# A change to a kernel

A Trainium2 kernel in Tile. Each change is traced through the code before it is run; then its result is given, and at the end why.

## The inputs

From the reference program:

~~~python
kernel_name = 'mk_sandwich_d1_jaxref_r4_2d3a0d'
~~~

The reference program's inputs, by name, type and shape:

~~~text
L0_attn_x: float32 [4, 1024, 512]
L0_attn_Wq: float32 [512, 512]
L0_attn_Wv: float32 [512, 512]
L0_attn_Wo: float32 [512, 512]
L0_attn_Wg: float32 [512, 512]
L0_attn_ln_gamma: float32 [512]
L0_attn_ln_beta: float32 [512]
L0_attn_beta: float32 [16]
L0_ffn_gate_w: float32 [512, 1536]
L0_ffn_up_w: float32 [512, 1536]
L0_ffn_down_w: float32 [1536, 512]
L0_ffn_gate_scale: float32 [1536]
L0_ffn_up_scale: float32 [1536]
L0_ffn_down_scale: float32 [512]
~~~

## The kernel

This version passes the check below. Parts that the changes do not touch are left out, as marked.

~~~python
import math
from contextlib import ExitStack
import concourse.bass as bass
import concourse.tile as tile
from concourse import mybir
from concourse.bass import ds, ts
from concourse.masks import make_identity
from concourse._compat import with_exitstack
F32 = mybir.dt.float32
I32 = mybir.dt.int32
F32R = mybir.dt.float32r
F8 = mybir.dt.float8e4
# ... lines 13 to 38 left out
):
    nc = tc.nc
    NT, D = x.shape
    I = gate_w.shape[1]
    NC = D // P
    NI = I // P
    TB = 512
    NS = TB // P
# ... lines 47 to 49 left out
    const = ctx.enter_context(tc.tile_pool(name="const", bufs=1))
    wpool = ctx.enter_context(tc.tile_pool(name="weights", bufs=1))
    xpool = ctx.enter_context(tc.tile_pool(name="x", bufs=2 * NS))
# ... lines 53 to 55 left out
    dram = ctx.enter_context(tc.tile_pool(name="dram", bufs=2 * NS, space=bass.MemoryType.DRAM))
# ... lines 57 to 68 left out
    def load_x(t, s, queues):
        xt = xpool.tile([P, D], F32, tag="x", name=f"x_{t}_{s}")
        w = D // len(queues)
        for h, queue in enumerate(queues):
            queue.dma_start(xt[:, ts(h, w)], x[ds(t * TB + s * P, P), ts(h, w)])
        return xt
    x_first = [load_x(0, s, [sp, act]) for s in range(NS)]
    def load_const(src, cols, name, queue=None):
        t = const.tile([P, cols], F32, tag=name, name=name)
        (queue or sp).dma_start(t, src)
        return t
    def load_square(src, name):
        w = wpool.tile([P, NC, D], F32, tag=name, name=name)
        v = src.rearrange("(c p) f -> p c f", p=P)
        for h in range(2):
            sp.dma_start(w[:, 2 * h : 2 * h + 2, :], v[:, 2 * h : 2 * h + 2, :])
        return w
    beta_sb = load_const(beta, NC, "beta_sb", act)
    wv_sb = load_square(wvT, "wv_sb")
    wq_sb = load_square(wqT, "wq_sb")
    gate_sb = wpool.tile([P, NC, I], F32R, tag="gate_sb", name="gate_sb")
    up_sb = wpool.tile([P, NC, I], F32R, tag="up_sb", name="up_sb")
    down_sb = wpool.tile([P, NI, D], F32R, tag="down_sb", name="down_sb")
    gate_v = gate_w.rearrange("(c p) f -> p c f", p=P)
    up_v = up_w.rearrange("(c p) f -> p c f", p=P)
    down_v = down_w.rearrange("(c p) f -> p c f", p=P)
    PW = 2 * NC * P
    pieces = []
    for h in range(NI // 2):
# ... lines 98 to 107 stand in the diff
    mean_r = const.tile([P, P], F32R, tag="mean_r", name="mean_r")
    mean_w = mean_r.bitcast(F32)
    dve.memset(mean_w, 1.0 / D)
    eps_sb = const.tile([P, 1], F32, tag="eps_sb", name="eps_sb")
    dve.memset(eps_sb, EPS)
    nhalf = const.tile([P, NS], F32, tag="nhalf", name="nhalf")
    dve.memset(nhalf, -0.5)
    carry = const.tile([P, NC], F32, tag="carry", name="carry")
    over = const.tile([P, len(pieces)], F32, tag="over", name="over")
    total = const.tile([P, 1], F32, tag="total", name="total")
    lam = const.tile([P, NC], F32, tag="lam", name="lam")
    act.activation(lam[:, 0:1], eps_sb, AF.Exp)
    def decay():
        act.activation(lam, beta_sb, AF.Exp, scale=-math.log(2.0))
        dve.tensor_scalar(lam, lam, -1.0, 1.0, ALU.mult, ALU.add)
        dve.tensor_scalar(lam, lam, TINY, 1.0, ALU.max, ALU.min)
    def scratch(n):
        t = big.tile([P, 4, PW], F32, tag=f"x1n{n}", name=f"scr_{n}")
        return [t[:, j, :] for j in range(4)]
    s0, s1 = scratch(0), scratch(1)
    eighths = [s1[3].bitcast(F8)[:, ts(k, PW)] for k in range(2)]
    parts = s0 + s1[:3]
    places = [n if n < 4 else 4 + (n - 4) % 3 for n in range(len(pieces))]
    freed_by = [
        max((m for m in range(n) if places[n] == places[m]), default=None)
        for n in range(len(pieces))
# ... lines 134 to 142 stand in the diff
        for m in range(n + 1, len(pieces)):
            if freed_by[m] == n:
                load_piece(m)
    def round_weights():
        for n in range(len(pieces)):
# ... lines 148 to 154 stand in the diff
                eighth = eighths[n % 2]
# ... lines 156 to 162 stand in the diff
    def rounds(n):
        for _ in range(n):
            next(rounding, None)
    def pass_over():
        dve.reduce_sum(total, over, mybir.AxisListType.X)
        dve.tensor_scalar(total, total, 0.0, None, ALU.mult)
        bits = total.bitcast(I32)
        dve.tensor_scalar(bits, bits, 0x7F800000, None, ALU.bitwise_and)
        column = dram.tile([P, 1], I32, tag="beyond", name="beyond", bufs=1)
        sp.dma_start(column, bits)
        yield
        row = work.tile([P, TB], I32, tag="ret", name="row")[0:1, :P]
        sp.dma_start(row, column.rearrange("p o -> o p"))
        yield
        dve.tensor_reduce(bits[0:1], row, mybir.AxisListType.X, ALU.max)
        sp.dma_start(flag, bits[0:1])
        yield
    passing = pass_over() if flag is not None else iter(())
    def stats(src, mv):
        st = small.tile([P, 6], F32, tag="st", name="st")
        dve.bn_stats(st, src)
        dve.bn_aggr(mv, st)
    def rstd_in_place(var, n):
        pool.tensor_scalar(var, var, EPS, 1.0, ALU.add, ALU.mult)
        pool.tensor_tensor(var, var, nhalf[:, :n], ALU.pow)
    def moments(src):
        mv = small.tile([P, 2], F32, tag="mv", name="mv")
        stats(src, mv)
        rstd_in_place(mv[:, 1:2], 1)
        return mv
    def center_scale(dst, src, mv):
        dve.tensor_scalar(dst, src, mv[:, 0:1], mv[:, 1:2], ALU.subtract, ALU.mult)
# ... lines 195 to 207 left out
    def in_order(bank):
        return bank.rearrange("p (u k) -> p k u", k=2)
    def project(po, w, col, parts, tokens=slice(None)):
        out = po.rearrange("p (g j) -> p g j", j=Q) if len(parts[0].shape) == 4 else po
        for c in range(NC):
            for h, part in enumerate(parts):
# ... lines 214 to 216 left out
                pe.matmul(
                    to, w[:, c, ts(col, P)], row,
                    start=(c == 0 and h == 0), stop=(c == NC - 1 and h == len(parts) - 1),
                )
    homes = {"pa0": ps_a, "pa1": ps_a, "pf": ps_f, "pd0": ps_d, "pd1": ps_d, "pd2": ps_d, "pd3": ps_d}
    pa_turn = [1]
    def ps_tile(name, home="pa"):
# ... lines 224 to 226 left out
        elif home[:2] == "pa":
            pa_turn[0] = int(home[2])
        return homes[home].tile([P, TB], F32, tag=home, name=name)
    def turn(src, name, home="pa"):
        pt = ps_tile(name, home).rearrange("p (c j) -> p c j", c=NC)
        for c in range(NC):
            pe.transpose(pt[:, c, :], src[:, ts(c, P)], ident)
        return pt
    def turn_by_blocks(dst, src, tag, name):
# ... lines 236 to 238 left out
        for b in range(NQ):
            sp.dma_start(
                m[:, b].rearrange("(a i) c j -> i a (c j)", a=NQ),
                t[ts(b, Q)].rearrange("i a c j -> i a (c j)"),
# ... lines 243 to 254 left out
    class Splitter:
# ... lines 256 to 264 left out
        def new_slots(self):
# ... lines 266 to 268 left out
            pairs.append(down_sb[:, NI - 2 : NI, :])
# ... lines 270 to 272 left out
        def copy(self, n):
            k, c = units[n]
            parts = operands.setdefault((k, c), {})
            parts["top"] = dram.tile([P, D], F32, tag=f"top_{k}{c}", name=f"dtop_{k}{c}", bufs=1)
            if k == "o":
                sp.dma_start(parts["top"], woT[ts(c, P), :])
            else:
                src = self.inputs[k].rearrange("(c p) f -> p c f", p=P)[:, :, ts(c, P)]
                sp.dma_start(self.by_chunk(parts["top"]), src)
        def load(self, k):
            w = wpool.tile([P, NC, D], F32R, tag=f"w{k}_sb", name=f"w{k}_units")
            for c in range(NC):
                sp.dma_start(w.bitcast(F32)[:, :, ts(c, P)], self.by_chunk(operands[k, c]["top"]))
            self.raw[k] = w
        def split(self, n):
            k, c = units[n]
            if k == "o":
                w, top = wo_parts["top"].bitcast(F32)[:, c], self.room[n % 2]
                low, diff = wo_parts["low"][:, c], top
            else:
                w, top = self.raw[k].bitcast(F32)[:, :, ts(c, P)], self.by_chunk(self.room[n % 2])
                low, diff = self.slot_of[k, c] = self.slots[len(self.slot_of) % len(self.slots)]
            dve.tensor_scalar(top.bitcast(I32), w.bitcast(I32), TOP_MASK, None, ALU.bitwise_and)
            dve.tensor_tensor(low, w, top, ALU.subtract)
            dve.scalar_tensor_tensor(diff, top, -LOW, low.bitcast(F32), ALU.mult, ALU.add)
            act.activation(low, low.bitcast(F32), AF.Copy, scale=1.0 / LOW)
            self.at_work[n] = {"diff": diff} if k == "o" else {"diff": diff, "low": low}
        def store(self, n):
            k, c = units[n]
            for part, ap in self.at_work.pop(n).items():
                t = dram.tile([P, D], F32, tag=f"{part}_{k}{c}", name=f"d{part}_{k}{c}", bufs=1)
                operands.setdefault((k, c), {})[part] = t
                sp.dma_start(t if k == "o" else self.by_chunk(t), ap if k == "o" else ap.bitcast(F32))
        def part(self, k, c, part):
            if part == "top":
                return self.raw[k][:, :, ts(c, P)]
            return self.slot_of[k, c][("low", "diff").index(part)]
        def keep(self, n):
            k, c = units[n]
            if c == 0:
                room = big.tile([P, 2, NC, D], F32R, tag="x1n0", name="wo_parts")
                wo_parts["top"], wo_parts["low"] = room[:, 0], room[:, 1]
# ... lines 315 to 324 stand in the diff
            for what in self.times.get(when, "").split():
                if what == "r":
                    self.new_room()
                else:
                    do[what[0]](int(what[1:]))
    RING = 4
    fetched, taken, done = [0], [0], [-RING]
    rings = []
    def fetch_weights(count=1):
        done[0] += count
        while fetched[0] < min(done[0] + RING, len(stream)):
            n = fetched[0]
            k, c, part = stream[n]
            if n == 0:
                rings.append(wpool.tile([P, RING, D], F32R, tag="wv_sb", name="w_ring"))
            sp.dma_start(rings[0].bitcast(F32)[:, n % RING], operands[k, c][part])
            fetched[0] += 1
    def next_unit(*what):
        n = taken[0]
        assert stream[n] == what, (stream[n], what)
        taken[0] += 1
        return rings[0][:, n % RING]
    gaps = {
        -2: [("begin", "v", 0)], -1: [("end", "v", 0), ("begin", "v", 1)],
        0: [("end", "v", 1)], 1: [("begin", "v", 2)], 2: [("end", "v", 2), ("begin", "v", 3)],
        3: [("end", "v", 3)], 4: [("begin", "q", 0)], 5: [("end", "q", 0), ("begin", "q", 1)],
        6: [("end", "q", 1)], 7: [("begin", "q", 2)], 8: [("end", "q", 2), ("begin", "q", 3)],
        9: [("end", "q", 3)], 10: [("begin", "g", 0)], 12: [("end", "g", 0)],
        13: [("begin", "g", 1)], 14: [("end", "g", 1)], 15: [("begin", "g", 2)],
        16: [("end", "g", 2)], 17: [("begin", "g", 3)], 18: [("end", "g", 3)],
# ... lines 355 to 359 left out
    class Retention:
# ... lines 361 to 364 left out
        def __init__(self, t, xt=None):
            self.t = t
            self.xt = xt or [load_x(t, s, [sp]) for s in range(NS)]
            self.mv = small.tile([P, NS, 2], F32, tag="mv4", name=f"mv4_{t}", bufs=2)
# ... lines 369 to 376 left out
        def stats(self, s):
            stats(self.xt[s], self.mv[:, s, :])
        def rstd(self, s=None):
            if s is None:
                rstd_in_place(self.mv[:, :, 1], NS)
            else:
                rstd_in_place(self.mv[:, s, 1:2], 1)
        def load_again(self):
            self.xt = [load_x(self.t, s, [sp]) for s in range(NS)]
        def new_xnT(self):
            if self.passes and not self.fast:
                home = down_sb[:, NI // 2 : NI // 2 + NC, :]
                self.xnT = home.rearrange("p a (g c j) -> p (a g) c j", c=NC, j=Q)
                self.low, self.diff = (w[:, :, I // 2 : I // 2 + TB] for w in (gate_sb, up_sb))
            else:
                kind = F32R if self.fast else F32
                self.xnT = big.tile([P, TB // Q, NC, Q], kind, tag="xnT", name=f"xnT_{self.t}")
            self.by_chunk = self.xnT.rearrange("p g c j -> p c g j")
        def shift(self):
            mean, rstd = self.mv[:, :, 0], self.mv[:, :, 1]
            pool.tensor_scalar(mean, mean, -1.0, 1.0, ALU.mult, ALU.mult)
            pool.tensor_tensor(mean, mean, rstd, ALU.mult)
        def norm_x(self, s, shifted=False):
            if self.fast:
                mean, rstd = self.mv[:, s, 0:1], self.mv[:, s, 1:2]
                act.activation(self.xt[s], self.xt[s], AF.Identity, bias=mean, scale=rstd)
                self.x1n[s] = self.xt[s]
                return
            xn = work.tile([P, D], F32, tag="tok", name=f"xn_{self.t}_{s}", bufs=4)
            if shifted:
                mean, rstd = self.mv[:, s, 0:1], self.mv[:, s, 1:2]
                act.activation(xn, self.xt[s], AF.Identity, bias=mean, scale=rstd)
            else:
                center_scale(xn, self.xt[s], self.mv[:, s, :])
            self.x1n[s] = xn
        def turn_x(self, s, home="pa"):
            self.ptx[s] = turn(self.x1n.pop(s), f"ptx_{self.t}_{s}", home)
        def keep_x(self, s, copy=act.copy):
            copy(self.by_chunk[:, :, ts(s, NQ)], self.ptx.pop(s).rearrange("p c (b j) -> p c b j", j=Q))
        def cut_x(self, s):
            x = self.ptx.pop(s)
            self.top[s] = top = work.tile([P, NC, P], F32, tag="tok", name=f"top_{self.t}_{s}", bufs=4)
            dve.tensor_scalar(top.bitcast(I32), x.bitcast(I32), TOP_MASK, None, ALU.bitwise_and)
            act.copy(self.by_chunk[:, :, ts(s, NQ)], top.rearrange("p c (b j) -> p c b j", j=Q))
            dve.tensor_tensor(self.low[:, :, ts(s, P)], x, top, ALU.subtract)
        def part_x(self, s):
            low = self.low[:, :, ts(s, P)].bitcast(F32)
            dve.scalar_tensor_tensor(
                self.diff[:, :, ts(s, P)], low, -1.0 / LOW, self.top.pop(s), ALU.mult, ALU.add
            )
        def flip_x(self, s):
            if s == 0:
                self.m = dram.tile([TB, D], F32, tag="turn_x", name=f"mx_{self.t}", bufs=2)
# ... lines 430 to 438 left out
        def store_x(self, s):
            sp.dma_start(self.m[ts(s, P), :], self.flipped.pop(s))
        def send_x(self, s):
            self.flip_x(s)
            self.store_x(s)
        def fetch_x(self, s=None):
            xnT = self.xnT.bitcast(F32)
            tokens, groups = (slice(None), slice(None)) if s is None else (ts(s, 2 * P), ts(s, 2 * P // Q))
            for a in range(NQ):
                sp.dma_start(
                    xnT[ts(a, Q), groups].rearrange("p g c j -> p g (c j)"),
                    self.m[tokens, ts(a, P)].rearrange("(g i) f -> i g f", i=Q),
                )
        def quarter(self, part, k):
            n = TB // Q // NS
            if part is self.xnT:
                return self.by_chunk[:, :, ts(k, n)]
            return part[:, :, ts(k, P)].rearrange("p c (g j) -> p c g j", j=Q)
        def low_of(self, k):
            if k == 0:
                self.low = wpool.tile([P, NC, TB], F32R, tag="wo_sb" if self.t > FAST else "wq_sb", name=f"low_{self.t}")
            if self.t == FAST and k < 2:
                if k == 0:
                    self.tops = work.tile([P, 2, D], F32, tag="xn", name=f"tops_{self.t}", bufs=1)
                top = self.tops[:, k, :]
            elif self.t > FAST and k == NS - 1:
                top = work.tile([P, 2, D], F32, tag="xn", name=f"top_{self.t}_{k}", bufs=1)[:, 0, :]
            elif k == NS - 2:
                top = work.tile([P, D], F32, tag="rstd", name=f"top_{self.t}_{k}", bufs=1)
            else:
                top = work.tile([P, D], F32, tag="ret", name=f"top_{self.t}_{k}")
            self.top[k] = top = top.rearrange("p (c g j) -> p c g j", c=NC, j=Q)
            x = self.quarter(self.xnT, k)
            dve.tensor_scalar(top.bitcast(I32), x.bitcast(I32), TOP_MASK, None, ALU.bitwise_and)
            dve.tensor_tensor(self.quarter(self.low, k), x.bitcast(F32), top, ALU.subtract)
        def diff_of(self, k):
# ... lines 475 to 477 left out
            dve.scalar_tensor_tensor(
                self.quarter(self.diff, k), low, -1.0 / LOW, self.top.pop(k), ALU.mult, ALU.add
            )
        def pass_of(self, bank, k, c, part):
            if self.fast:
                w = next_unit(k, c, part).rearrange("p (c f) -> p c f", c=NC)
            else:
                w = splitter.part(k, c, part)
# ... lines 486 to 495 left out
        def begin(self, k, c, home):
# ... lines 497 to 499 left out
            act.activation(bank, bank, AF.Copy, scale=1.0 + LOW)
        def end(self, k, c):
            bank = self.bank.pop((k, c))
            self.pass_of(bank, k, c, "diff")
            bank = in_order(bank)
            if k == "v":
# ... lines 506 to 508 left out
                for h in range(2):
                    y = self.y[:, c, ts(h, H)]
                    dve.tensor_tensor_scan(
                        y, lam[:, c : c + 1].to_broadcast([P, H]), bank[:, h], start,
                        ALU.mult, ALU.add,
# ... lines 514 to 516 left out
            elif k == "q":
                y = self.y
                yc = y[:, c, :].rearrange("p (h f) -> p h f", h=2)
                dve.tensor_tensor(yc, bank, yc, ALU.mult)
                if c == 0:
                    self.sum = work.tile([P, TB], F32, tag="rstd", name=f"ysum_{self.t}", bufs=1)
                elif c == 1:
# ... lines 524 to 528 left out
        def gap(self, n):
            for what, k, c in gaps.get(n, ()):
                if what == "end":
                    self.end(k, c)
                else:
                    self.begin(k, c, f"pa{c % 2}")
        def mid(self, c):
# ... lines 536 to 543 left out
        def cut_y(self, *chunks):
            for c in chunks:
# ... lines 546 to 549 left out
                act.copy(self.y_top[c], top)
        def rest_of_y(self):
            self.y_diff = big.tile([P, NC, TB], F32R, tag="y", name=f"y_diff_{self.t}")
            for c in range(NC):
                dve.scalar_tensor_tensor(
                    self.y_diff[:, c, :], self.y_low[:, c, :].bitcast(F32), -1.0 / LOW,
                    self.y_top[c].bitcast(F32), ALU.mult, ALU.add,
# ... lines 557 to 560 left out
        def o_pass(self, part, s):
# ... lines 562 to 568 left out
            for c in range(NC):
# ... lines 570 to 575 left out
                pe.matmul(
                    as_read(self.po[s]), y[c][:, ts(s, P)], in_turn(w),
                    start=part == "top" and c == 0, stop=True, skip_group_check=True,
                )
                if part == "diff" and s == NS - 1:
                    fetch_weights()
            if part == "low":
                act.activation(self.po[s], self.po[s], AF.Copy, scale=1.0 + LOW)
# ... lines 584 to 587 left out
        def scan(self, c):
            self.ret[c] = ret = work.tile([P, TB], F32, tag="ret", name=f"ret_{self.t}_{c}")
            first = (self.t * TB) % seq == 0
            dve.tensor_tensor_scan(
# ... lines 592 to 595 left out
                ALU.mult,
# ... lines 597 to 603 left out
        def y_of(self, c):
            if c == 0:
                self.y = big.tile([P, NC, TB], F32, tag="y", name=f"y_{self.t}")
                self.sum = work.tile([P, TB], F32, tag="rstd", name=f"ysum_{self.t}", bufs=1)
            y = self.y
            dve.tensor_tensor(y[:, c, :], self.pq.pop(c), self.ret.pop(c), ALU.mult)
            if c == 1:
                pool.tensor_tensor(self.sum, y[:, 0, :], y[:, 1, :], ALU.add)
            elif c > 1:
                pool.tensor_tensor(self.sum, self.sum, y[:, c, :], ALU.add)
        def halves(self):
            self.hi, self.lo = (
                work.tile([P, TB], F32R, tag="ret", name=f"half_{self.t}") for _ in range(2)
            )
            act.copy(self.hi, self.sum)
            dve.tensor_tensor(self.lo, self.sum, self.hi, ALU.subtract)
# ... lines 620 to 625 left out
        def mean(self):
            self.mu = ps_tile(f"mu_{self.t}", "pa1" if self.fast else "pa")
            self.average(self.mu)
        def center_y(self):
            y = self.y
            self.sum = work.tile([P, TB], F32, tag="rstd", name=f"sqsum_{self.t}", bufs=1)
            for c in range(NC):
                dve.tensor_tensor(y[:, c, :], y[:, c, :], self.mu, ALU.subtract)
                if c == 0:
                    act.activation(self.sum, y[:, 0, :], AF.Square)
                else:
                    sq = work.tile([P, TB], F32, tag="ret", name=f"sq_{self.t}_{c}")
                    act.activation(sq, y[:, c, :], AF.Square)
                    pool.tensor_tensor(self.sum, self.sum, sq, ALU.add)
# ... lines 640 to 648 left out
        def rstd_y(self):
            dve.reciprocal(self.column, self.column)
            self.sum = work.tile([P, TB], F32, tag="rstd", name=f"rstd_{self.t}", bufs=1)
# ... lines 652 to 655 left out
        def gate(self, c, home="pa"):
            self.pg[c] = ps_tile(f"pg_{self.t}_{c}", home)
            project(self.pg[c], wg_sb, c, [self.by_chunk])
        def silu(self, c):
            home = big if c == 3 else work
            tag, bufs = ("fuse", 3) if home is big else ("sg", 3)
            self.g[c] = home.tile([P, TB], F32, tag=tag, name=f"g_{self.t}_{c}", bufs=bufs)
            act.activation(self.g[c], self.pg.pop(c), AF.Silu)
        def g_of(self, c, home="pa"):
            self.gate(c, home)
            self.silu(c)
        def scale_y(self, c):
            y = self.y
            dve.scalar_tensor_tensor(
                y[:, c, :], y[:, c, :], gamma_sb[:, c : c + 1], self.sum, ALU.mult, ALU.mult
            )
        def gate_y(self, c):
            y = self.y[:, c, :]
            if self.passes:
                g = self.mid(c)
            else:
                g = self.g.pop(c)
            dve.scalar_tensor_tensor(y, y, lnb_sb[:, c : c + 1], g, ALU.add, ALU.mult)
# ... lines 679 to 681 left out
        def o(self, s, home="pa"):
            self.po[s] = ps_tile(f"po_{self.t}_{s}", home)
            for c in range(NC):
                pe.matmul(
                    self.po[s], self.y[:, c, ts(s, P)], wo_sb[:, c, :],
# ... lines 687 to 690 left out
        def x1_of(self, s):
# ... lines 692 to 694 left out
            if self.fast:
                to, po = to.rearrange("p (k u) -> p k u", k=2), in_order(po)
# ... lines 697 to 714 left out
        def part(self, h, s):
            part = self.x1nT[:, h, :, ts(s, P)]
# ... lines 717 to 719 left out
        def upper_of(self, s):
            act.copy(self.part(0, s), self.pt[s])
# ... lines 722 to 724 left out
    class Ffn:
        def __init__(self, a):
# ... lines 727 to 731 left out
            self.x1, self.d = [], [None] * NS
# ... lines 733 to 736 left out
        def gate(self, i):
            pg = ps_f.tile([P, TB], F32, tag="pf", name=f"pfg_{self.t}_{i}")
            project(pg, gate_sb, i, self.parts)
            self.g[i] = work.tile([P, TB], F32, tag="sg", name=f"gate_{self.t}_{i}", bufs=3)
            act.activation(self.g[i], pg, AF.Silu, scale=gs_sb[:, i : i + 1])
        def up(self, i):
            self.pu = ps_f.tile([P, TB], F32, tag="pf", name=f"pfu_{self.t}_{i}")
            project(self.pu, up_sb, i, self.parts)
        def fuse(self, i):
            g = self.g[i]
            dve.scalar_tensor_tensor(g, self.pu, us_sb[:, i : i + 1], g, ALU.mult, ALU.mult)
            k = i % 7
            if self.last and k > 2:
                f = self.more[(k - 3) // 2][:, (k - 3) % 2, :, :]
            else:
                f = big.tile([P, 2, TB], F32R, tag="fuse", name=f"fuse_{self.t}_{i}", bufs=3)
            act.copy(f[:, 0, :], g)
            self.f[i] = f
        def rest(self, i):
            f = self.f[i]
            dve.tensor_tensor(f[:, 1, :], self.g.pop(i), f[:, 0, :], ALU.subtract)
        def sums(self):
            self.pds = [ps_tile(f"pd_{self.t}_{s}", f"pd{s}") for s in range(NS)]
        def down(self, i, tokens=None):
            f = self.f[i]
            for s in range(NS) if tokens is None else tokens:
                for h in range(2):
                    pe.matmul(
                        as_read(self.pds[s]), in_order(f[:, h, :])[:, s // 2, ts(s % 2, P)],
                        down_sb[:, i, :].rearrange("p (k u) -> p u k", k=2),
                        start=(i == 0 and h == 0), stop=(i == NI - 1 and h == 1),
                    )
        def fetch(self, first=0, last=NS):
            for s in range(first, last):
                x1 = xpool.tile([P, D], F32, tag="x", name=f"x1_{self.t}_{s}")
                sp.dma_start(x1, self.kept[s])
                self.x1.append(x1)
        def scale(self, s):
# ... lines 775 to 781 stand in the diff
            if s is None:
                rstd_in_place(self.mv[:, :, 1], NS)
            else:
                rstd_in_place(self.mv[:, s, 1:2], 1)
        def shift(self):
            mean, rstd = self.mv[:, :, 0], self.mv[:, :, 1]
            pool.tensor_scalar(mean, mean, -1.0, 1.0, ALU.mult, ALU.mult)
            pool.tensor_tensor(mean, mean, rstd, ALU.mult)
        def norm_shifted(self, s):
            mean, rstd = self.mv[:, s, 0:1], self.mv[:, s, 1:2]
            act.activation(self.d[s], self.d[s], AF.Identity, bias=mean, scale=rstd)
        def root(self, s):
            var = self.mv[:, s, 1:2]
            act.activation(var, var, AF.Sqrt, bias=eps_sb)
        def inverse(self, s):
            var = self.mv[:, s, 1:2]
            dve.reciprocal(var, var)
        def norm(self, s, center=center_scale):
            center(self.d[s], self.d[s], self.mv[:, s, :])
        def add(self, s, engine=pool):
            if engine is dve and s == NS - 1:
                return self.add_halves(s)
            engine.tensor_tensor(self.d[s], self.d[s], self.x1[s], ALU.add)
            self.store(s)
        def add_halves(self, s):
            for h, queue in enumerate((sp, act)):
                cols = ts(h, D // 2)
                dve.tensor_tensor(self.d[s][:, cols], self.d[s][:, cols], self.x1[s][:, cols], ALU.add)
                queue.dma_start(out[ds(self.t * TB + s * P, P), cols], self.d[s][:, cols])
        def store(self, s):
            sp.dma_start(out[ds(self.t * TB + s * P, P), :], self.d[s])
# ... lines 813 to 815 left out
    idle = ps_d.tile([P, P], F32, tag="pd0", name="idle")
    splitter = Splitter()
    for n in range(8, 12):
        splitter.copy(n)
    b = Retention(1)
    splitter.load("g")
    wg_sb = splitter.raw["g"].bitcast(F32)
# ... lines 823 to 826 left out
    ds_sb = load_const(down_s.to_broadcast([P, D]), D, "ds_sb")
    splitter.new_room()
    splitter.new_slots()
    a = Retention(0, x_first)
    a.new_xnT()
    warm(14)
    early, later = slice(0, TB // Q // 2), slice(TB // Q // 2, TB // Q)
    a.stats(0)
    a.rstd(0)
    for s in range(NS):
        if s + 1 < NS:
            a.stats(s + 1)
            a.rstd(s + 1)
        a.norm_x(s)
        a.turn_x(s)
        a.keep_x(s)
        if s == 0:
            warm(4)
        if s == 1:
            warm(2)
            a.v(0, "pf", early)
        if s == 3:
            a.v(1, "pf", early)
    decay()
    for n in range(4):
        splitter.copy(n)
    for n in range(2):
        load_piece(n)
    wo_sb = load_square(woT, "wo_sb")
    a.v(0, "pf", later)
# ... lines 857 to 867 stand in the diff
    splitter.store(8)
    a.q(2)
# ... lines 870 to 876 stand in the diff
    for n in range(2, 4):
        load_piece(n)
# ... lines 879 to 926 stand in the diff
    rounds(3)
# ... lines 928 to 936 stand in the diff
    a.o_moments(1)
# ... lines 938 to 952 stand in the diff
    a.upper_of(0)
    a.o_moments(3)
    a.x1_moments(2)
    a.x1_of(3)
    a.x1n_of(2)
    a.rest_of(0)
    b.begin("v", 1, "pf")
    a.turn_x1n(1)
    a.upper_of(1)
    b.end("v", 0)
    splitter.split(5)
    splitter.store(4)
    b.begin("v", 2, "pd0")
    a.rest_of(1)
    b.end("v", 1)
    a.turn_x1n(2)
    a.upper_of(2)
    b.begin("v", 3, "pd1")
    a.x1_moments(3)
    a.x1n_of(3)
    a.rest_of(2)
    b.end("v", 2)
    splitter.split(6)
# ... lines 976 to 982 stand in the diff
    b.end("q", 0)
# ... lines 984 to 998 stand in the diff
        fast = b is not None and b.fast
        for i in range(NI):
            if t > 0 and (t > 1 or i) and not (fast and i == 11):
                (f if i else l).rest((i - 1) % NI)
            if t == 0 and i == 0:
                n = Retention(2)
            if t > 0 and b and i == 0 and t < NB - 2:
                n = Retention(t + 2)
            if l and not n and i == 0:
                l.fetch()
            if n and t and i == 1:
                n.stats(2)
                n.stats(3)
                n.rstd()
                n.shift()
            if l and i == 2:
                for s in range(NS if b else NS // 2):
                    l.scale(s)
            if l and not b and i == 3:
                for s in range(NS // 2, NS):
                    l.scale(s)
            if l and not b and i in (6, 7):
                for s in range(2 * i - 12, 2 * i - 10):
                    l.norm(s)
                    l.add(s)
            if fast and i == 3:
                l.stats(3)
                l.rstd()
                l.shift()
            if t == 0 and i == 4:
                b.z(0)
# ... lines 1030 to 1043 stand in the diff
                n.store_x(2)
                n.store_x(3)
            if n and t and i == 7:
                n.fetch_x(1)
            if fast and i == 8:
                b.o_moments(0)
                b.o_moments(1)
                b.x1_of(0)
                b.x1_of(1)
            if n and t and i == 8:
                n.low_of(0)
                n.low_of(1)
            if fast and i == 2:
                l.stats(0)
            if fast and i == 6:
# ... lines 1059 to 1071 stand in the diff
                b.z(1)
            if t == 0 and i == 5:
                b.z(2)
# ... lines 1075 to 1081 stand in the diff
            if t == 0 and 7 <= i < 9:
                b.move_x1n(i - 7)()
            if t == 0 and 8 <= i < 10:
                b.upper_of(i - 8)
            if t == 0 and 6 <= i < 9:
                b.o_moments(i - 6)
            if fast and i == 9:
                b.x1_moments(0)
                b.x1_moments(1)
                b.x1n_of(0, shift_scale)
                b.x1n_of(1, shift_scale)
                if n:
                    n.diff_of(0)
                    n.diff_of(1)
            if fast and i == 10:
                b.x1_of(2)
                b.x1_of(3)
            f.up(i)
            if n and i == 11:
                n.gap(-2)
# ... lines 1102 to 1107 stand in the diff
                b.o_moments(3)
            if b and i == (11 if t else 10):
                b.x1n_of(3, center_scale)
            if fast and i == 11:
                f.rest(10)
            if t == 0 and i == 10:
                b.upper_of(2)
            if fast and i == 9:
                b.o_moments(2)
                loads = [b.move_x1n(s) for s in range(2)]
            if fast and i == 11:
                for s in range(2):
                    b.upper_of(s)
                    b.rest_of(s)
            if t == 0 and i == 3:
                b.rstd_y()
            if fast and i == 4:
                b.halves()
            if fast and i < 6:
                b.gap(3 * i + 1)
            if n and t and i == 1:
                for s in range(NS):
                    n.norm_x(s)
                n.flip_x(0)
                n.flip_x(1)
            if fast and i == 2:
                l.stats(1)
            if fast and i == 3:
                b.halves()
                l.norm_shifted(0)
                l.norm_shifted(1)
                l.add(0)
                l.add(1)
            if fast and i == 5:
                for c in range(NC):
                    b.scale_y(c)
            if fast and i == 5:
                for s in (2, 3):
                    l.norm_shifted(s)
                    l.add(s)
            if fast and i == 6:
                b.split_y(*range(NC))
            if fast and i == 7:
                b.rest_of_y()
            splitter.at(t, i, "mid")
            if t == NB - 1 and 1 < i < 5:
                next(passing, None)
            if n and t and i == 2:
                l.fetch(0, 2)
            if fast and 7 <= i < 10:
                b.o_gap(3 * i - 20)
            if fast and i == 9:
                for load in loads:
                    load()
                b.o_moments(3)
# ... lines 1163 to 1171 stand in the diff
            if fast and i == 10:
                b.x1_moments(2)
                b.x1_moments(3)
                b.x1n_of(2)
                if n:
# ... lines 1177 to 1202 stand in the diff
            if t == 0 and 8 <= i < 11:
                b.rest_of(i - 8)
            if n and t > 0 and i in (6, 7):
                if i == 6:
# ... lines 1207 to 1215 stand in the diff
            if t == 0 and i == 8:
                fetch_weights(RING)
            if i == f.lag:
                f.sums()
            if f.lag <= i < (NI if b else NI - 1):
                f.down(i - f.lag)
            elif l and i < 2 and (b or i == 0):
                l.down(NI - 2 + i if b else NI - 1)
            if b and not n and i == 11:
                b.turn_x1n(2)
                b.upper_of(2)
                b.rest_of(2)
                b.turn_x1n(3)
                b.upper_of(3)
                b.rest_of(3)
                f.down(NI - 2)
            if n and i == 11:
                if t:
                    b.turn_x1n(2, "pf")
                    b.upper_of(2)
                    b.rest_of(2)
                b.turn_x1n(3, "pf")
                b.upper_of(3)
                b.rest_of(3)
            if fast and i < 3:
# ... lines 1241 to 1243 left out
            if fast and i == 2:
                l.stats(2)
            if fast and i == 3:
                b.mean()
                b.center_y()
# ... lines 1249 to 1261 left out
            splitter.at(t, i, "end")
            if n and t and i == 0:
                n.stats(0)
                n.stats(1)
# ... lines 1266 to 1283 left out
    for s in range(2, NS):
        for i in steps:
            l.down(i, [s])
    for s in range(NS):
        l.scale(s)
        l.stats(s)
# ... lines 1290 to 1293 left out
        l.norm(s, shift_scale if s < NS - 1 else center_scale)
    l.add(NS - 1, dve)
@with_exitstack
def round_exactly(ctx: ExitStack, tc: tile.TileContext, kept, weights, names):
    nc = tc.nc
    const = ctx.enter_context(tc.tile_pool(name="units", bufs=1))
# ... lines 1300 to 1304 left out
    with tc.tile_pool(name="pieces", bufs=3) as pool:
        for src, name in zip(weights, names):
            dst = kept.tile(list(src.shape), F32, tag=name, name=name)
            for r in range(src.shape[0] // P):
                w = pool.tile([P, src.shape[1]], F32, tag="w", name=f"{name}_w_{r}")
                c = pool.tile([P, src.shape[1]], F32, tag="c", name=f"{name}_c_{r}")
                nc.sync.dma_start(w, src[ts(r, P), :])
# ... lines 1312 to 1316 left out
                nc.vector.tensor_tensor(c, w, w, ALU.mult)
                nc.vector.tensor_scalar(c, c, 448.0**2, 3e38, ALU.is_gt, ALU.mult)
                nc.vector.tensor_scalar(c, c, 3e38, None, ALU.mult)
                nc.vector.tensor_scalar(c, c, 0.0, None, ALU.mult)
                nc.vector.tensor_tensor(w, w, c, ALU.add)
                nc.sync.dma_start(dst[ts(r, P), :], w)
# ... lines 1323 to 1336 left out
def kernel(**inputs):
# ... lines 1338 to 1345 left out
    B, L, D = x.shape
# ... lines 1347 to 1374 left out
~~~

## The check

Each version is built for the chip and then run in the instruction-level simulator with its race detector on. The run must end, and the outputs must be finite and agree with the reference within bounds. A version can fail by a data race, a semaphore race, a deadlock, NaN or inf, wrong values, a read of memory that it has not written, or a refusal by the build. The simulator fills memory that was never written with NaN and refuses most reads of bytes that still belong to an earlier tile. Tile gives a tile its slot at its first write; tiles of one tag take their slots in the order in which the code first writes them, while other ready work may be reordered; a deadlock over slots is found when the kernel is built. The race detector takes semaphore waits and drains, with what follows from them, as order. Queue order serves between TensorE's matmuls and transposes, except in the row-tile case below; on another engine it does not order a compute instruction's write after an earlier compute instruction's read, whatever the distance. It also counts as data races, when nothing orders them, two engines on one PSUM bank and 32-partition quadrant, reads included; two matmuls from different row tiles of one tiling mode into one bank and quadrant; and two Pool instructions in which different Q7 cores both read or both write the same 16 partitions, the cores being counted from each operand's start partition. A wait on an engine's compute instruction covers its earlier compute instructions. Most reads of SBUF or PSUM bytes last written under another tensor's name are refused, padding included.

## Change 1, to the kernel above

~~~diff
--- before.py
+++ after.py
@@ -98,10 +98,7 @@
         pieces += [
             (gate_sb[:, :, ts(h, 2 * P)], gate_v[:, :, ts(h, 2 * P)]),
             (up_sb[:, :, ts(h, 2 * P)], up_v[:, :, ts(h, 2 * P)]),
-            (
-                down_sb[:, ts(h, 2), :].rearrange("p a (k u) -> p a u k", k=2),
-                down_v[:, ts(h, 2), :],
-            ),
+            (down_sb[:, ts(h, 2), :], down_v[:, ts(h, 2), :]),
         ]
     ident = const.tile([P, P], F32, tag="ident", name="ident")
     make_identity(nc, ident)
@@ -134,9 +131,6 @@
     ]
     def as_dst(z, n):
         return z.rearrange("p (a b) -> p a b", a=2 if n % 3 == 2 else NC)
-    def like(z, n):
-        z = as_dst(z, n)
-        return z.rearrange("p a (u k) -> p a u k", k=2) if n % 3 == 2 else z
     def load_piece(n):
         sp.dma_start(as_dst(parts[places[n]], n), pieces[n][1])
     def load_next(n):
@@ -148,7 +142,7 @@
             w = parts[places[n]]
             if flag is None:
                 yield
-                act.copy(pieces[n][0], like(w, n))
+                act.copy(pieces[n][0], as_dst(w, n))
                 load_next(n)
                 yield
             else:
@@ -156,7 +150,7 @@
                 dve.tensor_copy(eighth, w, saturate=False)
                 load_next(n)
                 yield
-                act.activation(pieces[n][0], like(eighth, n), AF.Copy, accum_out=over[:, n : n + 1])
+                act.activation(pieces[n][0], as_dst(eighth, n), AF.Copy, accum_out=over[:, n : n + 1])
                 yield
             yield
     rounding = round_weights()
@@ -315,10 +309,9 @@
             sp.dma_start(wo_parts["top"].bitcast(F32)[:, c], operands[k, c]["top"])
         times = {
             (0, 1, "end"): "c12", (0, 2, "end"): "c13", (0, 3, "end"): "c14", (0, 4, "end"): "c15",
-            (1, 0, "mid"): "r w12 w13",
-            (1, 0, "end"): "w14 w15", (1, 1, "end"): "s12", (1, 2, "start"): "s13",
-            (1, 2, "end"): "k12 s14", (1, 3, "start"): "k13", (1, 3, "end"): "s15 k14",
-            (1, 4, "mid"): "k15",
+            (1, 0, "start"): "r w12 w13 w14 w15", (1, 0, "mid"): "s12", (1, 0, "end"): "s13",
+            (1, 1, "start"): "k12", (1, 1, "mid"): "k13", (1, 3, "start"): "s14",
+            (1, 3, "end"): "s15", (1, 4, "start"): "k14", (1, 4, "end"): "k15",
         }
         def at(self, *when):
             do = {"c": self.copy, "s": self.split, "k": self.store, "w": self.keep}
@@ -775,7 +768,11 @@
             if s == 0:
                 self.mv = small.tile([P, NS, 2], F32, tag="mv4", name=f"mvd_{self.t}", bufs=2)
             self.d[s] = work.tile([P, D], F32, tag="tok", name=f"d_{self.t}_{s}", bufs=4)
-            dve.tensor_tensor(self.d[s], self.pds[s], ds_sb, ALU.mult)
+            halves = "p (k u) -> p k u"
+            dve.tensor_tensor(
+                self.d[s].rearrange(halves, k=2), in_order(self.pds[s]), ds_sb.rearrange(halves, k=2),
+                ALU.mult,
+            )
         def stats(self, s):
             stats(self.d[s], self.mv[:, s, :])
         def rstd(self, s=None):
@@ -857,11 +854,19 @@
     a.scan(0)
     a.v(1, "pf", later)
     a.scan(1)
+    b.stats(0)
     a.q(0)
     a.y_of(0)
+    b.stats(1)
+    b.stats(2)
     a.q(1)
     a.y_of(1)
+    b.stats(3)
+    b.rstd()
+    b.shift()
     splitter.split(8)
+    for s in range(NS):
+        b.norm_x(s, True)
     a.v(2, "pf")
     a.scan(2)
     splitter.split(9)
@@ -870,7 +875,9 @@
     a.y_of(2)
     splitter.split(10)
     splitter.store(9)
-    b.stats(0)
+    b.new_xnT()
+    b.turn_x(0, "pd0")
+    b.turn_x(1, "pd1")
     a.v(3, "pf")
     a.scan(3)
     splitter.load("v")
@@ -879,48 +886,38 @@
     for n in range(4, 8):
         splitter.copy(n)
     splitter.store(10)
-    for s in range(1, NS):
-        b.stats(s)
+    b.turn_x(2, "pd2")
+    b.turn_x(3, "pd3")
+    b.cut_x(0)
     a.q(3)
     splitter.load("q")
     for n in range(4, 7):
         load_piece(n)
     a.y_of(3)
-    b.rstd()
-    b.shift()
     splitter.split(11)
-    rounds(2)
+    b.cut_x(1)
     a.g_of(0, "pf")
-    for s in range(NS):
-        b.norm_x(s, True)
     a.mean()
     a.center_y()
     splitter.store(11)
-    b.new_xnT()
     a.g_of(1, "pf")
-    b.turn_x(0, "pd0")
-    b.turn_x(1, "pd1")
-    b.cut_x(0)
-    b.cut_x(1)
-    a.gate(2, "pf")
-    b.turn_x(2, "pd2")
-    b.turn_x(3, "pd3")
     b.cut_x(2)
     b.cut_x(3)
+    rounds(3)
+    a.g_of(2, "pf")
     splitter.split(0)
-    rounds(3)
-    a.silu(2)
     a.gate(3, "pf")
-    a.silu(3)
-    splitter.store(0)
     a.var()
     for s in range(NS):
         b.part_x(s)
     a.rstd_y()
+    a.silu(3)
+    splitter.store(0)
     for c, home in enumerate(("pa0", "pf", "pf", "pa1")):
         b.begin("g", c, home)
     for c in range(NC):
         a.z(c)
+    rounds(3)
     for c in range(NC):
         b.end("g", c)
     splitter.split(1)
@@ -928,9 +925,9 @@
     a.o(0, "pd0")
     splitter.split(2)
     splitter.store(1)
-    rounds(3)
     a.o_moments(0)
     a.x1_of(0)
+    rounds(2)
     a.o(1, "pd1")
     splitter.split(3)
     splitter.store(2)
@@ -938,15 +935,15 @@
     a.x1_moments(0)
     a.x1_of(1)
     a.x1n_of(0)
+    rounds(1)
     a.o(2, "pd2")
-    rounds(1)
+    splitter.split(4)
     a.o_moments(2)
     a.x1_moments(1)
     a.x1_of(2)
     a.x1n_of(1)
     splitter.store(3)
     a.o(3, "pd3")
-    splitter.split(4)
     a.new_x1nT()
     b.begin("v", 0, "pf")
     a.turn_x1n(0)
@@ -976,7 +973,6 @@
     splitter.store(5)
     b.begin("q", 0, "pd2")
     b.end("v", 3)
-    rounds(3)
     b.begin("q", 1, "pd3")
     a.turn_x1n(3)
     a.upper_of(3)
@@ -984,15 +980,15 @@
     splitter.split(7)
     splitter.store(6)
     a.rest_of(3)
-    rounds(3)
     b.begin("q", 2, "pf")
     b.end("q", 1)
+    rounds(3)
     b.begin("q", 3, "pf")
-    rounds(3)
     b.end("q", 2)
     rounds(3)
     b.end("q", 3)
     splitter.store(7)
+    rounds(3)
     l = None
     for t in range(NB):
         f, n = Ffn(a), None
@@ -1030,14 +1026,14 @@
             if t == 0 and 7 <= i < 11:
                 b.x1_moments(i - 7)
             f.gate(i)
-            if t == 0 and i in (4, 5):
-                n.norm_x(2 * i - 8, True)
-                n.norm_x(2 * i - 7, True)
+            if t == 0 and i in (5, 6):
+                n.norm_x(2 * i - 10, True)
+                n.norm_x(2 * i - 9, True)
             if fast and i < 7:
                 b.gap(3 * i)
             if fast and 7 <= i < 10:
                 b.o_gap(3 * i - 21)
-            if t == 0 and i == 6:
+            if t == 0 and i == 7:
                 n.fetch_x()
             splitter.at(t, i, "start")
             if n and t and i == 2:
@@ -1059,13 +1055,7 @@
                 b.gate_y(3)
                 b.cut_y(3)
             if t == 0 and i == 1:
-                b.mean()
-                b.center_y()
-            if t == 0 and i == 2:
-                n.stats(2)
-                n.stats(3)
-                n.rstd()
-                n.shift()
+                b.halves()
             if t == 0 and i == 3:
                 b.var()
             if t == 0 and i == 4:
@@ -1075,7 +1065,7 @@
                 b.z(3)
             if t == 0 and 6 <= i < 10:
                 b.o(i - 6)
-            if t == 0 and i == 7:
+            if t == 0 and i == 8:
                 b.new_x1nT()
             if t == 0 and 7 <= i < 10:
                 b.x1n_of(i - 7)
@@ -1102,6 +1092,11 @@
             if fast and i == 11:
                 b.new_x1nT()
             f.fuse(i)
+            if t == 0 and i == 1:
+                b.mean()
+                b.center_y()
+            if t == 0 and i == 2:
+                b.halves()
             if t == 0 and i == 9:
                 load = b.move_x1n(2)
                 load()
@@ -1163,9 +1158,9 @@
             if n and t and i == 8:
                 n.low_of(2)
                 n.low_of(3)
-            if t == 0 and i in (7, 8):
-                n.low_of(2 * i - 14)
-                n.low_of(2 * i - 13)
+            if t == 0 and i in (8, 9):
+                n.low_of(2 * i - 16)
+                n.low_of(2 * i - 15)
             if t == 0 and i == 10:
                 n.diff_of(0)
                 n.diff_of(1)
@@ -1177,26 +1172,20 @@
                     n.diff_of(2)
                     n.diff_of(3)
             if t == 0:
-                if i == 0:
-                    rounds(3)
-                    b.halves()
-                    rounds(3)
-                elif i == 2:
-                    rounds(5)
-                    b.halves()
-                    rounds(1)
-                elif i < 6:
-                    rounds(6)
+                rounds(3 if i < 6 else 6 if i < 8 else 0)
                 if i < 11:
                     f.rest(i)
-                if i < 2:
+                if i < 4:
                     n.stats(i)
+                if i == 3:
+                    n.rstd()
+                    n.shift()
             if l and not b and i in (4, 5):
                 l.stats(2 * i - 8)
                 l.stats(2 * i - 7)
                 if i == 5:
                     l.rstd()
-            if n and i == (6 if t else 5):
+            if n and i == 6:
                 n.new_xnT()
             if t == 0 and 6 <= i < 10:
                 b.x1_of(i - 6)
@@ -1207,9 +1196,9 @@
                     n.fetch_x(0)
             if fast and i == 6:
                 b.load_again()
-            if t == 0 and i in (4, 5):
-                n.send_x(2 * i - 8)
-                n.send_x(2 * i - 7)
+            if t == 0 and i in (5, 6):
+                n.send_x(2 * i - 10)
+                n.send_x(2 * i - 9)
             if t == 0 and i == 10:
                 n.diff_of(2)
                 n.diff_of(3)
~~~

### Trace

1. The diff in order, without judgement.
- `pieces`: the down destination becomes plain `down_sb[:, ts(h, 2), :]`, and `like` goes. The two ACT roundings read through `as_dst`.
- `times`: keeps, splits and stores of units 12–15 move within t=1.
- `Ffn.scale`: DVE reads `in_order(self.pds[s])` (PSUM `pd*`) and writes `d[s]` with `ds_sb`, all as `p k u`.
- Preamble: `b`'s stats, norms, turns (`pd0`–`pd3`) and cuts move earlier. `rounds` calls move, and so do `split(4)`, `store(0)` and the silus.
- Loop, t=0: halves, mean, center, `n`'s stats, norm, send, fetch, `new_xnT` and `low_of` move by an iteration or so. `b.new_x1nT` moves from i=7 to i=8. The `rounds` schedule is rewritten.

2. Does the plain down layout still give the right columns? With D=512, `down` streams `down_sb[:, i, :].rearrange("p (k u) -> p u k", k=2)`. Element (u,k) is now weight column k·256+u. The `as_read` body is not printed. If it keeps the streaming order, PSUM column 2u+k holds output k·256+u. `scale` reads `in_order` = `p (u k) -> p k u`, so (k,u) fetches column 2u+k and writes `d` at k·256+u. `x1_of` treats `po` in the same way under `self.fast`. The mapping closes for both `d` and `ds_sb`. The DVE instruction has one PSUM input and one SBUF input, which is legal: the Trainium skill allows at most one PSUM tensor input per Vector instruction.

3. The ACT rounding: `as_dst(eighth, n)` is [P,2,512] for n%3==2 and [P,4,256] otherwise. The destinations have the same shapes, and `accum_out=over[:, n : n + 1]` is unchanged.

4. `b`'s preamble. `b.norm_x` writes four `tok` tiles (bufs=4). All four `turn_x` calls precede `cut_x(0)`, whose `top` needs a `tok` slot. Slot 0 is freed by `turn_x(0, "pd0")`, so no slot wait loops back. `new_xnT` precedes every cut. `b.rstd()` follows the four stats and `b.shift()` precedes the norms. `part_x` comes after every cut.

5. The `wo` units: `split` uses `self.room[n % 2]` for units 12–15. New order: s12, s13, k12, k13, s14, s15, k14, k15. s14 reuses room 0 after k12, and s15 reuses room 1 after k13. Where `new_room` places the room is not printed. Tile orders overlapping accesses by their traced order.

6. The t=0 statistics: `n.stats(i)` for i=0..3, rstd and shift at 3, norms at 5 and 6, sends at 5 and 6, `new_xnT` at 6, fetch at 7, `low_of` at 8 and 9, `diff_of` from 10. Each producer precedes its consumer. In iteration 9 the last `low_of` calls still come before `diff_of(2)` at 10.
`b.halves` at i=1 precedes `b.mean`, and the second call at i=2 follows `center_y` and precedes `b.var` at i=3.

7. How many steps does the rounding generator need? The code uses i=11 as the last trip (`f.down(NI - 2)` at i==11), so NI=12. `range(NI // 2)` gives 6 trips of 3 pieces, which is 18 pieces, and `over` has 18 columns. With a flag, piece n takes: `dve.tensor_copy`, `load_next`, `yield`; `act.activation`, `yield`; `yield`. That is three `next` calls per piece. The destination is written on call 3n+2, so piece 17 needs call 53. In the `flag is None` branch the copy also comes on call 3n+2.

8. Calls supplied by the version before the change. Preamble: 2+3, the unchanged `rounds(3)` after `splitter.split(1)`, then 3+1+3+3+3+3 = 24. The loop gives 6 in each of i=0..5 = 36. The total is 60, enough for 53.

9. Calls supplied after the change. Preamble: 3 before `a.g_of(2, "pf")`, 3 after the `z` loop, 3 (the unchanged one), 2 after `a.x1_of(0)`, 1 before `a.o(2, "pd2")`. That is 12, or pieces 0–3, which suits `a.new_x1nT` if it takes `x1n0`. Then 3 after `b.end("q", 1)`, 3 after `b.end("q", 2)`, 3 after `store(7)`: 21 in all.
The loop runs `rounds(3 if i < 6 else 6 if i < 8 else 0)`, giving 6·3 + 2·6 = 30. The total is 51, which covers pieces 0 through 16 only.

10. Could an unseen call supply the rest? The preamble from `a.scan(0)` to `l = None` is fully printed between listing and diff, so its 21 is exact. Some lines late in the loop body are left out and cannot be checked. The moved `b.new_x1nT` at i=8 suggests that rounding was meant to end at i=7.

11. Which reads come too early for pieces that are done? The loop starts with pieces 0–6: gate h=0..2, up and down h=0,1. Piece 7 (up h=2) comes at i=0, used from i=4. Piece 9 (gate h=3) comes at i=2, used at i=6. Piece 10 (up h=3) comes at i=3. Piece 12 (gate h=4) comes at i=5 and 13 at i=6, used from i=8; 14 comes at i=6. Pieces 15 and 16 come at i=7, used from i=10. These deadlines hold.

12. Consequence for piece 17. It is `down_sb[:, 10:12, :]`. `load_piece(17)` is issued when piece 14 is done, but no printed call copies it out. `l.down(NI - 2 + i ...)` at t=1, i=0,1 reads rows 10 and 11. `pairs.append(down_sb[:, NI - 2 : NI, :])` makes those rows splitter scratch, so the matmuls can read leftover split parts: finite, wrong weights.

13. Consequence for `over`. `over = const.tile([P, len(pieces)], ...)` has no memset in the printed lines next to it. Its columns are written only by `accum_out=over[:, n : n + 1]`. Column 17 is therefore never written. `dve.reduce_sum(total, over, ...)` in `pass_over` reads all 18 columns when `next(passing, None)` runs in the last block, provided `flag` is given. That is a read of never-written SBUF, which the simulator fills with NaN, on every schedule.

14. Weighing. The layout change, slot order, statistics and `wo` order hold on the printed lines. The certain fault is the rounding count: 51 calls against 53, so piece 17 and `over[:, 17]` are skipped. The stale rows of `down_sb` show only in the final comparison. The unwritten column of `over` is met during the run, in the flagged path. The forecast is a read of never-written memory, with wrong values as the next candidate if NaN there is absorbed or `flag` is absent. The remaining doubt is a left-out `rounds` call in the loop.

Verdict before the run: it reads memory that it has not written, or goes out of bounds (chance of passing: 23 in 100).

### Result

The version read memory that it had not written, or went out of bounds.

~~~text
RuntimeError: Attempt to read data for sbuf tensor over_122 (id: 21) accessed memory that's partially uninitialized
~~~

## Trying a fix

Steps 7, 9 and 13 found this: `over_122` is `over`, and 21 calls in the preamble plus 30 in the loop stop at 51, while piece 17 writes column 17 on call 53. A repair has to supply two more calls before `b.new_x1nT` at i=8; i=5 has room.

~~~diff
--- before.py
+++ after.py
@@ -1173,5 +1173,5 @@
                     n.diff_of(3)
             if t == 0:
-                rounds(3 if i < 6 else 6 if i < 8 else 0)
+                rounds(3 if i < 5 else 6 if i < 8 else 0)
                 if i < 11:
                     f.rest(i)
~~~

The loop now supplies 5·3 + 3·6 = 33 calls, so the total is 54, exactly three for each of 18 pieces. Column 17 and the last rows of `down_sb` are written at i=7, before `b.new_x1nT` at i=8. Only pieces from 13 on move, each one earlier, and the version before the change wrote them sooner still. The remaining risk is a fault that this one hid, such as the earlier splits of units 12 and 13 in the left-out room. Chance of passing: 82 in 100.

The patched version passed the check.

The run confirms that the count was the fault and shows no second one; the patched version was not run on a chip. The patch cures it: piece 17 is now rounded at i=7, and only part of the change's later schedule is given up, at i=5. Raising the count at i=7 is another place, not tried. The sentence before the run that every piece from 13 on moves earlier is too broad: only pieces 13 and 15 are written in an earlier iteration, 14 stays at i=6 and 16 at i=7, and piece 17 was not written at all. That the calls must precede `b.new_x1nT` rests on its left-out body, a guess that no run tested.

## Why change 1 failed

A column filled through `accum_out` exists only once the generator has been driven past its write, and `dve.reduce_sum(total, over, ...)` reads the whole tile however far the generator came. The rule comes from the loop in `round_weights` itself: nothing finishes the pieces that the counted calls leave over. Before the change a surplus protected these lines: 60 calls were supplied.

A chip would be harmed (not run), since by the code `down_sb[:, 10:12, :]` would never receive its rounded weights and `l.down` multiplies by whatever is there, quite apart from the unwritten flag column.

The trace in hindsight. Steps 7 to 9 decided it, and step 13 named the read that fails; their counts stand when recounted.

Step 10 left open a `rounds` call in the left-out loop lines. The result closes that: no left-out line supplied the missing calls before the read, or the column would have been written. Step 14's doubt about an absent `flag` closes too: in the printed code only `pass_over` reads `over`, and it runs only with a flag.

Step 2 rested on the unprinted `as_read`, step 5 on the unprinted `new_room`, and step 9 on a guess about the tag of `a.new_x1nT`; NI=12 in step 7 is inferred. The second fault of step 12, unrounded `down_sb` rows, is absent from the patched version, whose 54 calls reach piece 17.

To carry over. When a change redistributes the steps of a generator that is driven by counted `next` calls, add up all calls on both sides and compare with the call on which the last item is written, then find who reads the items left over.
